# Causal attention layer followed by a routed mixture-of-experts feed-forward layer

A Trainium2 kernel in raw Bass, and a series of changes to it. Each change is traced through the code, then its result is given.

The kernel normalises all tokens, stores the transposed result in `xT`, and then walks over PAIRS pairs, each one batch and two heads. For every pair the sync engine loads weights and tokens into `wcur` and `xcur` and stacks the high and low parts of q and k, while the tensor engine forms scores, transposes, values and projections over 16 steps. The scalar engine takes exponentials and copies from PSUM, the vector engine computes maxima and denominators and adds projections into `stream`, and gpsimd scales `probs` by `rden`. A second phase runs over groups of four tiles through `all_groups`: routing, expert matmuls, and a store of `result` to `out`. Buffers alternate by parity, and counting semaphores with thresholds formed from the pair, step or group number order all engines.

## The inputs

The reference program's inputs, by name, type and shape:

~~~text
L0_attn_x: float32 [4, 1024, 128]
L0_attn_Wq: float32 [128, 1024]
L0_attn_Wkv: float32 [128, 2048]
L0_attn_Wo: float32 [1024, 128]
L0_attn_bo: float32 [128]
L0_ffn_gate_w: float32 [8, 128]
L0_ffn_correction_bias: float32 [8]
L0_ffn_Wg: float32 [8, 128, 64]
L0_ffn_Wu: float32 [8, 128, 64]
L0_ffn_Wd: float32 [8, 64, 128]
L0_ffn_Wg_s: float32 [128, 64]
L0_ffn_Wu_s: float32 [128, 64]
L0_ffn_Wd_s: float32 [64, 128]
~~~

## The kernel

This version passes the check below.

~~~python
from contextlib import ExitStack
import concourse.bass as bass
from concourse import mybir
from concourse.alu_op_type import AluOpType as ALU
F32 = mybir.dt.float32
F32R = mybir.dt.float32r
ACT = mybir.ActivationFunctionType
AX = mybir.AxisListType
P = 128
BANK = 512
LN_EPS = 1e-5
DEN_EPS = 1e-8
TOPK_EPS = 1e-20
ROUTED_SCALE = 2.5
TOPK, TOP_GROUPS = 4, 2
STEPS = 16
P_SLOTS = 8
PT_SLOTS = 4
LAG_T = 5
LAG_PV = 7
SHARED = {1: ("project", 0), 2: ("q", 0), 4: ("q", 1), 6: ("k", 0), 8: ("k", 1),
          10: ("project", 1), 12: ("v", 0), 14: ("v", 1)}
FILL = {("q", 0): 0, ("q", 1): 1, ("k", 0): 2, ("k", 1): 3, ("v", 0): 4, ("v", 1): 5}
FILLS = len(FILL)
SPLITS = 4
def groups_before(step):
    return sum(1 if s // 2 < 4 else 2 for s in range(step))
GROUPS = groups_before(STEPS)
def at_least(eng, sem, value):
    if isinstance(value, int) and value <= 0:
        return
    eng.wait_ge(sem, value)
def build(nc, x, Wq, Wkv, Wo, bo, gate_wT, bias, Wg, Wu, Wd, Wg_s, Wu_s, Wd_s, out):
    B, N, D = x.shape
    INNER = Wq.shape[1]
    DH = 64
    HP = INNER // P
    PAIRS = B * HP
    TB = N // P
    TILES = B * TB
    E, _, I = Wg.shape
    EI = E * I
    KD = EI // P
    NG = 4
    GS = E // NG
    QSCALE = float(DH) ** -0.5
    HALF = N // 2
    GT = HALF // P
    assert D == P and N == 2 * BANK and STEPS == 2 * TB and EI == BANK and HP == 8
    x_t = x.rearrange("b (t p) d -> p (b t) d", p=P)
    out_t = out.rearrange("b (t p) d -> p (b t) d", p=P)
    STACK_DMAS = 12
    Wo_t = Wo.rearrange("(k p) d -> p k d", p=P)
    Wd_t = Wd.rearrange("e i h -> (e i) h").rearrange("(k p) h -> p k h", p=P)
    ctx = ExitStack()
    with ctx:
        def sb(name, shape, dt=F32):
            return ctx.enter_context(nc.sbuf_tensor(name, shape, dt))
        def pb(name, shape):
            return ctx.enter_context(nc.psum_tensor(name, shape, F32))
        def sem(name):
            return ctx.enter_context(nc.semaphore(name))
        ident = sb("ident", [P, P])
        causal = sb("causal", [P, P])
        earlier = sb("earlier", [P, E, E])
        bo_all = sb("bo_all", [P, D])
        bias_all = sb("bias_all", [P, E])
        wo = sb("wo", [P, HP, D])
        wgate = sb("wgate", [P, E])
        wg = sb("wg", [P, EI])
        wu = sb("wu", [P, EI])
        wshared = sb("wshared", [P, 2 * I])
        wd = sb("wd", [P, KD + 1, D])
        stream = sb("stream", [P, TILES, D])
        xT = sb("xT", [P, B * N])
        stats = sb("stats", [P, TILES, 6])
        mean2 = sb("mean2", [P, TILES])
        mean = sb("mean", [P, TILES])
        diff = sb("diff", [P, TILES])
        var = sb("var", [P, TILES])
        m2 = sb("m2", [P, TILES])
        std = sb("std", [P, TILES])
        rstd = sb("rstd", [P, TILES])
        xcur = [sb(f"xcur{i}", [P, N]) for i in range(2)]
        wcur = [sb(f"wcur{i}", [P, 3, P]) for i in range(2)]
        q_high, q_low = sb("q_high", [P, N], F32R), sb("q_low", [P, N], F32R)
        k_high, k_low = sb("k_high", [P, N], F32R), sb("k_low", [P, N], F32R)
        q_stack = [sb(f"q_stack{i}", [P, 2, N], F32R) for i in range(2)]
        kh_stack = [sb(f"kh_stack{i}", [P, 2, N], F32R) for i in range(2)]
        kl_stack = [sb(f"kl_stack{i}", [P, 2, N], F32R) for i in range(2)]
        v = [sb(f"v{i}", [P, TB, P]) for i in range(2)]
        probs = [sb(f"probs{i}", [P, N]) for i in range(P_SLOTS)]
        probsT = [sb(f"probsT{i}", [P, N]) for i in range(PT_SLOTS)]
        heads = [sb(f"heads{i}", [P, N]) for i in range(2)]
        normed = probs[7][:].rearrange("p (t d) -> p t d", d=D)
        neg_max = sb("neg_max", [P, STEPS])
        den_left = sb("den_left", [P, STEPS])
        den_diag = sb("den_diag", [P, STEPS])
        den = sb("den", [P, STEPS])
        rden = sb("rden", [P, STEPS])
        ffn_in = [probsT[i][:, 0:GT * D].rearrange("p (t d) -> p t d", d=D) for i in range(2)]
        ffn_T = [probsT[2 + i][:, 0:GT * P] for i in range(2)]
        sig = [probs[i][:, 0:EI + I] for i in range(2)]
        act = [probs[2 + i][:, 0:EI + I] for i in range(2)]
        actT = [probs[4 + i][:, 0:(KD + 1) * P] for i in range(2)]
        result = [xcur[i][:, 0:GT * D] for i in range(2)]
        scores = [sb(f"scores{i}", [P, GT, E]) for i in range(2)]
        biased = sb("biased", [P, GT, E])
        group_score = sb("group_score", [P, GT, NG])
        tie_g, above_g = sb("tie_g", [P, GT, NG, NG]), sb("above_g", [P, GT, NG, NG])
        rank_g, keep_g = sb("rank_g", [P, GT, NG]), sb("keep_g", [P, GT, NG])
        choice = sb("choice", [P, GT, E])
        tie_e, above_e = sb("tie_e", [P, GT, E, E]), sb("above_e", [P, GT, E, E])
        rank_e, keep_e = sb("rank_e", [P, GT, E]), sb("keep_e", [P, GT, E])
        picked = sb("picked", [P, GT, E])
        total = sb("total", [P, GT])
        rtotal = sb("rtotal", [P, GT])
        weight = [sb(f"weight{i}", [P, GT, E]) for i in range(2)]
        s_ps = [pb(f"s_ps{i}", [P, N]) for i in range(2)]
        t_ps = [pb(f"t_ps{i}", [P, BANK]) for i in range(2)]
        o_ps = pb("o_ps", [P, BANK])
        m_ps = pb("m_ps", [P, BANK])
        sh_ps = [o_ps, m_ps]
        x_loaded = [sem(f"x_loaded{b}") for b in range(B)]
        w_loaded = sem("w_loaded")
        consts_set = sem("consts_set")
        consts_done = sem("consts_done")
        bo_added = sem("bo_added")
        stat_link = sem("stat_link")
        var_ready = sem("var_ready")
        std_ready = sem("std_ready")
        normed_ready = sem("normed_ready")
        normed_T = sem("normed_T")
        xT_ready = sem("xT_ready")
        pair_loaded = [sem(f"pair_loaded{i}") for i in range(2)]
        filled = sem("filled")
        act_took = sem("act_took")
        low_ready = sem("low_ready")
        stacked = sem("stacked")
        s_ready = sem("s_ready")
        max_ready = sem("max_ready")
        exp_done = sem("exp_done")
        diag_done = sem("diag_done")
        den_summed = sem("den_summed")
        rden_ready = sem("rden_ready")
        scaled = sem("scaled")
        t_ready = sem("t_ready")
        t_taken = sem("t_taken")
        pv_done = sem("pv_done")
        o_taken = sem("o_taken")
        projected = sem("projected")
        added = sem("added")
        f_normed = sem("f_normed")
        f_T = sem("f_T")
        f_T_taken = sem("f_T_taken")
        f_logits = sem("f_logits")
        f_scores = sem("f_scores")
        g_link = sem("g_link")
        f_rtotal = sem("f_rtotal")
        f_weight = sem("f_weight")
        f_up = sem("f_up")
        f_sig = sem("f_sig")
        f_sigw = sem("f_sigw")
        f_silu = sem("f_silu")
        f_act = sem("f_act")
        f_actT = sem("f_actT")
        f_actT_taken = sem("f_actT_taken")
        f_down = sem("f_down")
        f_result = sem("f_result")
        stored = sem("stored")
        block = ctx.enter_context(nc.Block())
        CONST_LOADS = 10
        LOADS = 4
        def half(c):
            return slice(c * HALF, (c + 1) * HALF)
        def tile_cols(t):
            return slice(t * P, (t + 1) * P)
        def all_pairs(eng, pair):
            pair(0, 0, True, False, True)
            with eng.Fori(0, (PAIRS - 2) // 2) as i:
                pair(i * 2 + 1, 1, True, True, True)
                pair(i * 2 + 2, 0, True, True, True)
            pair(PAIRS - 1, 1, True, True, False)
            pair(PAIRS, 0, False, True, False)
        def all_groups(eng, group):
            groups = TILES // GT
            group(-1, 1, False, False, True)
            group(0, 0, True, False, True)
            with eng.Fori(0, (groups - 2) // 2) as i:
                group(i * 2 + 1, 1, True, True, True)
                group(i * 2 + 2, 0, True, True, True)
            group(groups - 1, 1, True, True, False)
            group(groups, 0, False, True, False)
        def lagging(n, s, lag, cur, prev):
            u = s - lag
            if u >= 0:
                return (n, u, 0) if cur else None
            return (n - 1, u + STEPS, 1) if prev else None
        @block.sync
        def _(sp):
            for b in range(B):
                sp.dma_start(stream[:, b * TB:(b + 1) * TB, :],
                             x_t[:, b * TB:(b + 1) * TB, :]).then_inc(x_loaded[b], 16)
            sp.dma_start(bo_all[:], bo.partition_broadcast(P)).then_inc(w_loaded, 16)
            sp.dma_start(bias_all[:], bias.partition_broadcast(P)).then_inc(w_loaded, 16)
            sp.dma_start(wo[:], Wo_t).then_inc(w_loaded, 16)
            sp.dma_start(wgate[:], gate_wT).then_inc(w_loaded, 16)
            sp.dma_start(wg[:].rearrange("h (e i) -> h e i", e=E),
                         Wg.rearrange("e h i -> h e i")).then_inc(w_loaded, 16)
            sp.dma_start(wu[:].rearrange("h (e i) -> h e i", e=E),
                         Wu.rearrange("e h i -> h e i")).then_inc(w_loaded, 16)
            sp.dma_start(wshared[:, 0:I], Wg_s).then_inc(w_loaded, 16)
            sp.dma_start(wshared[:, I:2 * I], Wu_s).then_inc(w_loaded, 16)
            sp.dma_start(wd[:, 0:KD, :], Wd_t).then_inc(w_loaded, 16)
            sp.dma_start(wd[0:I, KD, :], Wd_s).then_inc(w_loaded, 16)
            def load(parity, c, token):
                sp.dma_start(wcur[parity][:, 0, :], Wq[:, bass.ds(c, P)]).then_inc(pair_loaded[parity], 16)
                sp.dma_start(wcur[parity][:, 1, :], Wkv[:, bass.ds(c, P)]).then_inc(pair_loaded[parity], 16)
                sp.dma_start(wcur[parity][:, 2, :],
                             Wkv[:, INNER:2 * INNER][:, bass.ds(c, P)]).then_inc(pair_loaded[parity], 16)
                sp.dma_start(xcur[parity][:], xT[:, bass.ds(token, N)]).then_inc(pair_loaded[parity], 16)
            def place(m):
                if isinstance(m, int):
                    return m % HP * P, m // HP * N
                return (m & (HP - 1)) * P, ((m >> 3) & (B - 1)) * N
            def stack_q(m, parity):
                for rows, part in ((0, q_high), (DH, q_low)):
                    for h in range(2):
                        sp.dma_start(q_stack[parity][rows:rows + DH, h, :].bitcast(F32),
                                     part[h * DH:(h + 1) * DH, :].bitcast(F32)).then_inc(stacked, 16)
            def stack_k(m, parity):
                for stack, part in ((kh_stack, k_high), (kl_stack, k_low)):
                    for rows in (0, DH):
                        for h in range(2):
                            sp.dma_start(stack[parity][rows:rows + DH, h, :].bitcast(F32),
                                         part[h * DH:(h + 1) * DH, :].bitcast(F32)).then_inc(stacked, 16)
            def prepare(m, parity):
                at_least(sp, low_ready, m * SPLITS + 2)
                stack_q(m, parity)
                at_least(sp, low_ready, m * SPLITS + SPLITS)
                stack_k(m, parity)
            sp.wait_ge(xT_ready, 2 * B)
            for m in range(2):
                load(m, *place(m))
            prepare(0, 0)
            def pair(n, parity, cur, prev, nxt):
                prepare(n + 1, 1 - parity)
                if not isinstance(n, int) or n + 2 < PAIRS:
                    load(parity, *place(n + 2))
            pair(0, 0, True, False, True)
            with sp.Fori(0, (PAIRS - 4) // 2) as i:
                pair(i * 2 + 1, 1, True, True, True)
                pair(i * 2 + 2, 0, True, True, True)
            pair(PAIRS - 3, 1, True, True, True)
            pair(PAIRS - 2, 0, True, True, True)
        @block.gpsimd
        def _(pool):
            nc.gpsimd.memset(ident[:], 0.0)
            nc.gpsimd.memset(causal[:], 1.0)
            nc.gpsimd.memset(earlier[:], 1.0).then_inc(consts_set, 1)
            pool.wait_ge(consts_set, 1)
            nc.gpsimd.affine_select(out=ident[:], in_=ident[:], compare_op=ALU.not_equal, fill=1.0,
                                    base=0, pattern=[[-1, P]], channel_multiplier=1)
            nc.gpsimd.affine_select(out=causal[:], in_=causal[:], compare_op=ALU.is_ge, fill=0.0,
                                    base=0, pattern=[[-1, P]], channel_multiplier=1)
            nc.gpsimd.affine_select(out=earlier[:], in_=earlier[:], compare_op=ALU.is_gt, fill=0.0,
                                    base=0, pattern=[[1, E], [-1, E]],
                                    channel_multiplier=0).then_inc(consts_done, 1)
            pool.wait_ge(w_loaded, CONST_LOADS * 16)
            for b in range(B):
                pool.wait_ge(normed_ready, 2 * b + 2)
                nc.gpsimd.tensor_tensor(
                    stream[:, b * TB:(b + 1) * TB, :], stream[:, b * TB:(b + 1) * TB, :],
                    bo_all[:].unsqueeze(1).to_broadcast([P, TB, D]), ALU.add).then_inc(bo_added, 1)
            def pair(n, parity, cur, prev, nxt):
                if not cur:
                    return
                for s in range(STEPS):
                    t, pr = s // 2, probs[s % P_SLOTS]
                    pool.wait_ge(rden_ready, n * STEPS + s + 1)
                    ins = nc.gpsimd.tensor_tensor(pr[:, 0:P], pr[:, 0:P],
                                                  rden[:, s:s + 1].to_broadcast([P, P]), ALU.mult)
                    if t > 0:
                        ins = nc.gpsimd.tensor_scalar(pr[:, P:(t + 1) * P], pr[:, P:(t + 1) * P],
                                                      rden[:, s:s + 1], 1.0, ALU.mult, ALU.mult)
                    ins.then_inc(scaled, 1)
            all_pairs(pool, pair)
            def weigh(g, par, j):
                n = g * GT + j
                pool.wait_ge(f_sig, n + 1)
                if j == 0:
                    pool.wait_ge(f_weight, g + 1)
                sg = sig[j % 2][:, 0:EI].rearrange("p (e i) -> p e i", e=E)
                nc.gpsimd.tensor_tensor(sg, sg, weight[par][:, j, :].unsqueeze(2).to_broadcast([P, E, I]),
                                        ALU.mult).then_inc(f_sigw, 1)
            with pool.Fori(0, B) as i:
                for par in range(2):
                    for j in range(GT):
                        weigh(i * 2 + par, par, j)
        @block.scalar
        def _(sc):
            sc.wait_ge(var_ready, 1)
            nc.scalar.activation(std[:], var[:], ACT.Sqrt).then_inc(std_ready, 1)
            with sc.Fori(0, B) as b:
                for c in range(2):
                    sc.wait_ge(normed_T, b * 2 + c + 1)
                    nc.scalar.copy(xT[:, bass.ds(b * N + c * HALF, HALF)], t_ps[c][:]).then_inc(xT_ready, 1)
            def take(m, parity, what, c):
                i = FILL[what, c]
                sc.wait_ge(filled, m * FILLS + i + 1)
                if what == "v":
                    if c == 0:
                        at_least(sc, pv_done, (m - 1) * TB)
                    nc.scalar.copy(v[parity][:, c * 4:(c + 1) * 4, :],
                                   m_ps[:].rearrange("p (t d) -> p t d", t=4)).then_inc(act_took, 1)
                    return
                if i == 0:
                    at_least(sc, stacked, m * STACK_DMAS * 16)
                high = q_high if what == "q" else k_high
                nc.scalar.activation(high[:, half(c)], m_ps[:], ACT.Copy,
                                     scale=QSCALE if what == "q" else 1.0).then_inc(act_took, 1)
            for what, c in FILL:
                take(0, 0, what, c)
            def exps(n, s):
                t, slot = s // 2, s % P_SLOTS
                if s >= P_SLOTS:
                    at_least(sc, t_ready, n * GROUPS + groups_before(s - P_SLOTS + 1))
                else:
                    at_least(sc, t_ready, (n - 1) * GROUPS + groups_before(s - P_SLOTS + 1 + STEPS))
                sc.wait_ge(max_ready, n * STEPS + s + 1)
                src, dst = s_ps[s % 2], probs[slot]
                if t > 0:
                    nc.scalar.activation(dst[:, 0:t * P], src[:, 0:t * P], ACT.Exp,
                                         bias=neg_max[:, s:s + 1], accum_out=den_left[:, s:s + 1])
                nc.scalar.activation(dst[:, tile_cols(t)], src[:, tile_cols(t)], ACT.Exp,
                                     bias=neg_max[:, s:s + 1]).then_inc(exp_done, 1)
            def take_T(n, u):
                t = u // 2
                at_least(sc, pv_done, n * TB + t - 1)
                for j0 in range(0, t + 1, 4):
                    k = min(4, t + 1 - j0)
                    g = groups_before(u) + j0 // 4
                    sc.wait_ge(t_ready, n * GROUPS + g + 1)
                    nc.scalar.copy(probsT[u % PT_SLOTS][:, j0 * P:(j0 + k) * P],
                                   t_ps[g % 2][:, 0:k * P]).then_inc(t_taken, 1)
            def pair(n, parity, cur, prev, nxt):
                for s in range(STEPS):
                    if cur:
                        exps(n, s)
                    late = lagging(n, s, LAG_T, cur, prev)
                    if late:
                        take_T(late[0], late[1])
                    if s in SHARED and nxt and SHARED[s][0] != "project":
                        take(n + 1, 1 - parity, *SHARED[s])
            all_pairs(sc, pair)
            sc.wait_ge(var_ready, 2)
            nc.scalar.activation(std[:], var[:], ACT.Sqrt).then_inc(std_ready, 1)
            def route_in(g, par):
                sc.wait_ge(f_T, g + 1)
                at_least(sc, f_up, (g - 1) * GT)
                nc.scalar.copy(ffn_T[par], t_ps[0][:]).then_inc(f_T_taken, 1)
                sc.wait_ge(f_logits, g + 1)
                at_least(sc, f_weight, g - 1)
                nc.scalar.activation(scores[par][:].rearrange("p t e -> p (t e)"),
                                     t_ps[1][:, 0:GT * E], ACT.Sigmoid).then_inc(f_scores, 1)
            def expert(g, par, j):
                n, k = g * GT + j, j % 2
                sc.wait_ge(f_up, n + 1)
                at_least(sc, f_silu, n - 1)
                nc.scalar.activation(sig[k][:, 0:EI], s_ps[k][:, 0:EI], ACT.Sigmoid)
                nc.scalar.activation(sig[k][:, EI:EI + I], sh_ps[k][:, 0:I],
                                     ACT.Sigmoid).then_inc(f_sig, 1)
            def expert_T(g, par, j):
                n, k = g * GT + j, j % 2
                at_least(sc, f_down, n - 1)
                sc.wait_ge(f_actT, n + 1)
                nc.scalar.copy(actT[k][:, 0:EI], t_ps[0][:])
                nc.scalar.copy(actT[k][0:I, EI:EI + P], t_ps[1][0:I, 0:P]).then_inc(f_actT_taken, 1)
            def group(g, par, cur, prev, nxt):
                if cur:
                    expert(g, par, 0)
                if prev:
                    expert_T(g - 1, 1 - par, GT - 1)
                if nxt:
                    route_in(g + 1, 1 - par)
                if cur:
                    for j in range(1, GT):
                        expert(g, par, j)
                        expert_T(g, par, j - 1)
                if prev:
                    store(g - 1, 1 - par)
            def store(g, par):
                sc.wait_ge(f_result, g * GT + GT)
                sc.dma_start(out_t[:, bass.ds(g * GT, GT), :],
                             result[par].rearrange("p (t d) -> p t d", d=D)).then_inc(stored, 16)
            all_groups(sc, group)
            sc.wait_ge(stored, TILES // GT * 16)
        @block.vector
        def _(dve):
            links = [0]
            def link(ins):
                links[0] += 1
                ins.then_inc(stat_link, 1)
                dve.wait_ge(stat_link, links[0])
            def spread():
                me, mo = stats[:, :, 1], stats[:, :, 4]
                nc.vector.tensor_tensor(mean2[:], me, mo, ALU.add)
                nc.vector.tensor_tensor(diff[:], me, mo, ALU.subtract)
                link(nc.vector.tensor_tensor(m2[:], stats[:, :, 2], stats[:, :, 5], ALU.add))
                nc.vector.tensor_scalar(mean[:], mean2[:], 0.5, None, ALU.mult)
                link(nc.vector.scalar_tensor_tensor(var[:], diff[:], 0.25, diff[:], ALU.mult, ALU.mult))
                link(nc.vector.scalar_tensor_tensor(var[:], m2[:], 1.0 / D, var[:], ALU.mult, ALU.add))
                nc.vector.tensor_scalar(var[:], var[:], LN_EPS, None, ALU.add).then_inc(var_ready, 1)
            def norm(dst, tile):
                return nc.vector.tensor_scalar(dst, stream[:, bass.ds(tile, 1), :],
                                               mean[:, bass.ds(tile, 1)], rstd[:, bass.ds(tile, 1)],
                                               ALU.subtract, ALU.mult)
            for b in range(B):
                dve.wait_ge(x_loaded[b], 16)
                for t in range(b * TB, (b + 1) * TB):
                    last = nc.vector.bn_stats(stats[:, t, :], stream[:, t, :])
            link(last)
            spread()
            dve.wait_ge(std_ready, 1)
            link(nc.vector.reciprocal(rstd[:], std[:]))
            for b in range(B):
                for c in range(2):
                    if b > 0:
                        dve.wait_ge(normed_T, 2 * b - 1 + c)
                    for t in range(4 * c, 4 * c + 4):
                        tile = b * TB + t
                        last = nc.vector.tensor_scalar(normed[:, t, :], stream[:, tile, :],
                                                       mean[:, tile:tile + 1], rstd[:, tile:tile + 1],
                                                       ALU.subtract, ALU.mult)
                    last.then_inc(normed_ready, 1)
            def low(m, what, c):
                dve.wait_ge(act_took, m * FILLS + FILL[what, c] + 1)
                high, rest = (q_high, q_low) if what == "q" else (k_high, k_low)
                nc.vector.scalar_tensor_tensor(
                    rest[:, half(c)], m_ps[:], QSCALE if what == "q" else 1.0,
                    high[:, half(c)].bitcast(F32), ALU.mult, ALU.subtract).then_inc(low_ready, 1)
            for what, c in FILL:
                if what != "v":
                    low(0, what, c)
            dve.wait_ge(consts_done, 1)
            dve.wait_ge(bo_added, B)
            def row_max(n, s):
                dve.wait_ge(s_ready, n * STEPS + s + 1)
                nc.vector.tensor_reduce(neg_max[:, s:s + 1], s_ps[s % 2][:], AX.X, ALU.max,
                                        negate=True).then_inc(max_ready, 1)
            def diagonal(n, s):
                dve.wait_ge(exp_done, n * STEPS + s + 1)
                blk = probs[s % P_SLOTS][:, tile_cols(s // 2)]
                nc.vector.scalar_tensor_tensor(blk, blk, 1.0, causal[:], ALU.mult, ALU.mult,
                                               accum_out=den_diag[:, s:s + 1]).then_inc(diag_done, 1)
            def denominator(n, s):
                dve.wait_ge(diag_done, n * STEPS + s + 1)
                if s // 2 > 0:
                    ins = nc.vector.tensor_scalar(den[:, s:s + 1], den_left[:, s:s + 1],
                                                  den_diag[:, s:s + 1], DEN_EPS, ALU.add, ALU.add)
                else:
                    ins = nc.vector.tensor_scalar(den[:, s:s + 1], den_diag[:, s:s + 1], DEN_EPS,
                                                  None, ALU.add)
                ins.then_inc(den_summed, 1)
            def invert(n, s):
                dve.wait_ge(den_summed, n * STEPS + s + 1)
                nc.vector.reciprocal(rden[:, s:s + 1], den[:, s:s + 1]).then_inc(rden_ready, 1)
            def take_heads(n, par, c):
                dve.wait_ge(pv_done, n * TB + 4 * (c + 1))
                if c == 0:
                    at_least(dve, projected, (n - 1) * 2)
                nc.vector.tensor_copy(heads[par][:, half(c)], o_ps[:]).then_inc(o_taken, 1)
            def add(n, c):
                dve.wait_ge(projected, n * 2 + c + 1)
                b = n // HP if isinstance(n, int) else (n >> 3) & (B - 1)
                dst = stream[:, bass.ds(b * TB + 4 * c, 4), :]
                nc.vector.tensor_tensor(dst, m_ps[:].rearrange("p (t d) -> p t d", t=4), dst,
                                        ALU.add).then_inc(added, 1)
            def pair(n, parity, cur, prev, nxt):
                for s in range(STEPS):
                    if cur:
                        row_max(n, s)
                    late = lagging(n, s, 2, cur, prev)
                    if late:
                        denominator(late[0], late[1])
                    late1 = lagging(n, s, 1, cur, prev)
                    if late1:
                        diagonal(late1[0], late1[1])
                    if late:
                        invert(late[0], late[1])
                    if prev and s in (2, 11):
                        add(n - 1, 0 if s == 2 else 1)
                    if nxt and s in (3, 5, 7, 9):
                        low(n + 1, *SHARED[s - 1])
                    if cur and s == 15:
                        take_heads(n, parity, 0)
                    if prev and s == 7:
                        take_heads(n - 1, 1 - parity, 1)
            all_pairs(dve, pair)
            dve.wait_ge(added, 2 * PAIRS)
            for t in range(TILES):
                last = nc.vector.bn_stats(stats[:, t, :], stream[:, t, :])
            link(last)
            spread()
            dve.wait_ge(std_ready, 2)
            link(nc.vector.reciprocal(rstd[:], std[:]))
            def norm_group(g, par):
                at_least(dve, f_T, g - 1)
                for j in range(GT):
                    tile = g * GT + j
                    if isinstance(tile, int):
                        src = stream[:, tile, :]
                        mu, rs = mean[:, tile:tile + 1], rstd[:, tile:tile + 1]
                    else:
                        src = stream[:, bass.ds(tile, 1), :].rearrange("p a d -> p (a d)")
                        mu, rs = mean[:, bass.ds(tile, 1)], rstd[:, bass.ds(tile, 1)]
                    last = nc.vector.tensor_scalar(ffn_in[par][:, j, :], src, mu, rs,
                                                   ALU.subtract, ALU.mult)
                last.then_inc(f_normed, 1)
            def route(g, par):
                ROUTE_LINKS = 15
                count = [0]
                def then(ins):
                    count[0] += 1
                    ins.then_inc(g_link, 1)
                    dve.wait_ge(g_link, g * ROUTE_LINKS + count[0])
                dve.wait_ge(f_scores, g + 1)
                sc_ = scores[par][:]
                then(nc.vector.tensor_tensor(biased[:], sc_,
                                             bias_all[:].unsqueeze(1).to_broadcast([P, GT, E]), ALU.add))
                pairs_ = biased[:].rearrange("p t (g s) -> p t g s", s=GS)
                then(nc.vector.tensor_tensor(group_score[:], pairs_[:, :, :, 0], pairs_[:, :, :, 1],
                                             ALU.add))
                def rank(values, n, tie, above, rank_, before):
                    other = values.unsqueeze(2).to_broadcast([P, GT, n, n])
                    own = values.unsqueeze(3).to_broadcast([P, GT, n, n])
                    nc.vector.tensor_tensor(above[:], other, own, ALU.is_gt)
                    then(nc.vector.tensor_tensor(tie[:], other, own, ALU.is_equal))
                    then(nc.vector.tensor_tensor(tie[:], tie[:],
                                                 before.unsqueeze(1).to_broadcast([P, GT, n, n]),
                                                 ALU.mult))
                    then(nc.vector.tensor_tensor(above[:], above[:], tie[:], ALU.add))
                    then(nc.vector.tensor_reduce(rank_[:], above[:], AX.X, ALU.add))
                rank(group_score[:], NG, tie_g, above_g, rank_g, earlier[:, 0:NG, 0:NG])
                then(nc.vector.tensor_scalar(keep_g[:], rank_g[:], float(TOP_GROUPS), None, ALU.is_lt))
                then(nc.vector.tensor_tensor(choice[:].rearrange("p t (g s) -> p t g s", s=GS), pairs_,
                                             keep_g[:].unsqueeze(3).to_broadcast([P, GT, NG, GS]),
                                             ALU.mult))
                rank(choice[:], E, tie_e, above_e, rank_e, earlier[:])
                then(nc.vector.scalar_tensor_tensor(picked[:], rank_e[:], float(TOPK), sc_, ALU.is_lt,
                                                    ALU.mult))
                then(nc.vector.tensor_reduce(total[:], picked[:], AX.X, ALU.add))
                nc.vector.tensor_scalar(total[:], total[:], TOPK_EPS, None, ALU.add).then_inc(g_link, 1)
                count[0] += 1
                dve.wait_ge(g_link, g * ROUTE_LINKS + count[0])
                assert count[0] == ROUTE_LINKS, count[0]
                nc.vector.reciprocal(rtotal[:], total[:]).then_inc(f_rtotal, 1)
                dve.wait_ge(f_rtotal, g + 1)
                at_least(dve, f_sigw, (g - 1) * GT)
                nc.vector.scalar_tensor_tensor(weight[par][:], picked[:], ROUTED_SCALE,
                                               rtotal[:].unsqueeze(2).to_broadcast([P, GT, E]),
                                               ALU.mult, ALU.mult).then_inc(f_weight, 1)
            def activate(g, par, j):
                n, k = g * GT + j, j % 2
                dve.wait_ge(f_sig, n + 1)
                dve.wait_ge(f_sigw, n + 1)
                at_least(dve, f_actT, n - 1)
                nc.vector.tensor_tensor(act[k][:, 0:EI], s_ps[k][:, 0:EI], sig[k][:, 0:EI], ALU.mult)
                nc.vector.tensor_tensor(act[k][:, EI:EI + I], sh_ps[k][:, 0:I],
                                        sig[k][:, EI:EI + I], ALU.mult).then_inc(f_silu, 1)
                dve.wait_ge(f_silu, n + 1)
                nc.vector.tensor_tensor(act[k][:, 0:EI], s_ps[k][:, EI:2 * EI], act[k][:, 0:EI], ALU.mult)
                nc.vector.tensor_tensor(act[k][:, EI:EI + I], sh_ps[k][:, I:2 * I],
                                        act[k][:, EI:EI + I], ALU.mult).then_inc(f_act, 1)
            def finish(g, par, j):
                n = g * GT + j
                dve.wait_ge(f_down, n + 1)
                if j == 0:
                    at_least(dve, stored, (g - 1) * 16)
                if isinstance(n, int):
                    src = stream[:, n, :]
                else:
                    src = stream[:, bass.ds(n, 1), :].rearrange("p a d -> p (a d)")
                nc.vector.tensor_tensor(result[par][:, tile_cols(j)], t_ps[1][:, P:2 * P], src, ALU.add)\
                    .then_inc(f_result, 1)
            def group(g, par, cur, prev, nxt):
                if cur:
                    activate(g, par, 0)
                if prev:
                    finish(g - 1, 1 - par, GT - 1)
                if nxt:
                    norm_group(g + 1, 1 - par)
                if cur:
                    activate(g, par, 1)
                    finish(g, par, 0)
                if nxt:
                    route(g + 1, 1 - par)
                if cur:
                    for j in range(2, GT):
                        activate(g, par, j)
                        finish(g, par, j - 1)
            all_groups(dve, group)
        @block.tensor
        def _(pe):
            pe.wait_ge(consts_done, 1)
            for b in range(B):
                for c in range(2):
                    pe.wait_ge(normed_ready, 2 * b + c + 1)
                    if b > 0:
                        pe.wait_ge(xT_ready, 2 * b - 1 + c)
                    for j in range(4):
                        last = nc.tensor.transpose(t_ps[c][:, tile_cols(j)], normed[:, 4 * c + j, :],
                                                   ident[:])
                    last.then_inc(normed_T, 1)
            def fill(m, parity, what, c):
                if what == "v":
                    for j in range(4):
                        last = nc.tensor.matmul(m_ps[:, tile_cols(j)], xcur[parity][:, tile_cols(4 * c + j)],
                                                wcur[parity][:, 2, :], start=True, stop=True)
                else:
                    last = nc.tensor.matmul(m_ps[:], wcur[parity][:, 0 if what == "q" else 1, :],
                                            xcur[parity][:, half(c)], start=True, stop=True)
                last.then_inc(filled, 1)
            pe.wait_ge(pair_loaded[0], LOADS * 16)
            for what, c in FILL:
                i = FILL[what, c]
                if 0 < i <= SPLITS:
                    pe.wait_ge(low_ready, i)
                elif i > SPLITS:
                    pe.wait_ge(act_took, i)
                fill(0, 0, what, c)
            def scores_of(n, parity, s):
                t, h = s // 2, s % 2
                if s == 0:
                    pe.wait_ge(stacked, (n * STACK_DMAS + STACK_DMAS) * 16)
                at_least(pe, exp_done, n * STEPS + s - 1)
                qs = q_stack[parity][:, h, tile_cols(t)]
                for c in range(2):
                    nc.tensor.matmul(s_ps[s % 2][:, half(c)], qs, kh_stack[parity][:, h, half(c)],
                                     start=True, stop=False)
                    last = nc.tensor.matmul(s_ps[s % 2][:, half(c)], qs, kl_stack[parity][:, h, half(c)],
                                            start=False, stop=True)
                last.then_inc(s_ready, 1)
            def transposes(n, u):
                pe.wait_ge(scaled, n * STEPS + u + 1)
                t = u // 2
                for j0 in range(0, t + 1, 4):
                    g = groups_before(u) + j0 // 4
                    at_least(pe, t_taken, n * GROUPS + g - 1)
                    for j in range(j0, min(j0 + 4, t + 1)):
                        last = nc.tensor.transpose(t_ps[g % 2][:, tile_cols(j - j0)],
                                                   probs[u % P_SLOTS][:, tile_cols(j)], ident[:])
                    last.then_inc(t_ready, 1)
            def values(n, parity, t):
                pe.wait_ge(t_taken, n * GROUPS + groups_before(2 * t + 2))
                if t == 0:
                    pe.wait_ge(act_took, n * FILLS + FILLS)
                if t % 4 == 0:
                    at_least(pe, o_taken, n * 2 + t // 4)
                for j in range(t + 1):
                    for h in range(2):
                        last = nc.tensor.matmul(
                            o_ps[h * DH:(h + 1) * DH, tile_cols(t % 4)], v[parity][:, j, h * DH:(h + 1) * DH],
                            probsT[(2 * t + h) % PT_SLOTS][:, tile_cols(j)], start=(j == 0), stop=(j == t))
                last.then_inc(pv_done, 1)
            def project(n, parity, c):
                pe.wait_ge(o_taken, n * 2 + c + 1)
                if isinstance(n, int):
                    w = wo[:, n % HP, :]
                else:
                    w = wo[:].rearrange("p k d -> p (k d)")[:, bass.ds((n & (HP - 1)) * D, D)]
                for j in range(4):
                    last = nc.tensor.matmul(m_ps[:, tile_cols(j)], heads[parity][:, tile_cols(4 * c + j)],
                                            w, start=True, stop=True)
                last.then_inc(projected, 1)
            def shared(n, parity, s, cur, prev, nxt):
                what, c = SHARED[s]
                if what == "project":
                    if not prev:
                        return
                    if c == 0 and cur:
                        pe.wait_ge(act_took, n * FILLS + FILLS)
                    elif c == 0:
                        pe.wait_ge(added, 2 * (n - 1))
                    elif nxt:
                        pe.wait_ge(low_ready, (n + 1) * SPLITS + SPLITS)
                    else:
                        pe.wait_ge(added, 2 * (n - 1) + 1)
                    project(n - 1, 1 - parity, c)
                    return
                if not nxt:
                    return
                i = FILL[what, c]
                if i == 0:
                    before = (n + 1) // 2 if isinstance(n, int) else (n + 1) >> 1
                    pe.wait_ge(pair_loaded[1 - parity], before * LOADS * 16 + LOADS * 16)
                    if prev:
                        pe.wait_ge(added, 2 * (n - 1) + 1)
                    else:
                        pe.wait_ge(act_took, (n + 1) * FILLS)
                elif i < SPLITS:
                    pe.wait_ge(low_ready, (n + 1) * SPLITS + i)
                elif i == SPLITS:
                    pe.wait_ge(low_ready, (n + 1) * SPLITS + SPLITS)
                    at_least(pe, added, 2 * n)
                else:
                    pe.wait_ge(act_took, (n + 1) * FILLS + i)
                fill(n + 1, 1 - parity, what, c)
            def pair(n, parity, cur, prev, nxt):
                for s in range(STEPS):
                    if cur:
                        scores_of(n, parity, s)
                    late = lagging(n, s, LAG_T, cur, prev)
                    if late:
                        transposes(late[0], late[1])
                    late = lagging(n, s, LAG_PV, cur, prev)
                    if late and late[1] % 2 == 1:
                        values(late[0], parity ^ late[2], late[1] // 2)
                    if s in SHARED:
                        shared(n, parity, s, cur, prev, nxt)
            all_pairs(pe, pair)
            def route_in(g, par):
                pe.wait_ge(f_normed, g + 1)
                at_least(pe, f_result, (g - 1) * GT)
                at_least(pe, f_actT_taken, (g - 1) * GT)
                for j in range(GT):
                    last = nc.tensor.transpose(t_ps[0][:, tile_cols(j)], ffn_in[par][:, j, :], ident[:])
                last.then_inc(f_T, 1)
                pe.wait_ge(f_T_taken, g + 1)
                for j in range(GT):
                    last = nc.tensor.matmul(t_ps[1][:, j * E:(j + 1) * E], ffn_T[par][:, tile_cols(j)],
                                            wgate[:], start=True, stop=True)
                last.then_inc(f_logits, 1)
            def up(g, par, j):
                n, k = g * GT + j, j % 2
                at_least(pe, f_act, n - 1)
                hT = ffn_T[par][:, tile_cols(j)]
                nc.tensor.matmul(s_ps[k][:, 0:EI], hT, wg[:], start=True, stop=True)
                nc.tensor.matmul(s_ps[k][:, EI:2 * EI], hT, wu[:], start=True, stop=True)
                nc.tensor.matmul(sh_ps[k][:, 0:2 * I], hT, wshared[:], start=True,
                                 stop=True).then_inc(f_up, 1)
            def down(g, j, scored):
                n, k = g * GT + j, j % 2
                pe.wait_ge(f_act, n + 1)
                at_least(pe, f_actT_taken, n)
                at_least(pe, f_result, n)
                at_least(pe, f_scores, scored)
                for b in range(KD):
                    nc.tensor.transpose(t_ps[0][:, tile_cols(b)], act[k][:, tile_cols(b)], ident[:])
                nc.tensor.transpose(t_ps[1][0:I, 0:P], act[k][:, EI:EI + I], ident[:])\
                    .then_inc(f_actT, 1)
                pe.wait_ge(f_actT_taken, n + 1)
                for b in range(KD):
                    nc.tensor.matmul(t_ps[1][:, P:2 * P], actT[k][:, tile_cols(b)], wd[:, b, :],
                                     start=(b == 0), stop=False)
                nc.tensor.matmul(t_ps[1][:, P:2 * P], actT[k][0:I, EI:EI + P], wd[0:I, KD, :],
                                 start=False, stop=True).then_inc(f_down, 1)
            def group(g, par, cur, prev, nxt):
                if cur:
                    up(g, par, 0)
                if prev:
                    down(g - 1, GT - 1, g + 1 if cur else g)
                if nxt:
                    route_in(g + 1, 1 - par)
                if cur:
                    for j in range(1, GT):
                        up(g, par, j)
                        down(g, j - 1, g + 2 if nxt else g + 1)
            all_groups(pe, group)
_INS = ["L0_attn_x", "L0_attn_Wq", "L0_attn_Wkv", "L0_attn_Wo", "L0_attn_bo", "L0_ffn_gate_w",
        "L0_ffn_correction_bias", "L0_ffn_Wg", "L0_ffn_Wu", "L0_ffn_Wd", "L0_ffn_Wg_s",
        "L0_ffn_Wu_s", "L0_ffn_Wd_s"]
def kernel(**inputs):
    import concourse.bacc as bacc
    import numpy as np
    from concourse.bass_utils import run_bass_kernel_spmd
    nc = bacc.Bacc("TRN2", target_bir_lowering=False, num_devices=1)
    arrays, args = {}, []
    for name in _INS:
        a = np.asarray(inputs[name])
        if name == "L0_ffn_gate_w":
            a = a.T
        a = np.ascontiguousarray(a)
        arrays[f"in_{name}"] = a
        args.append(nc.dram_tensor(f"in_{name}", a.shape, mybir.dt.from_np(a.dtype),
                                   kind="ExternalInput").ap())
    out = nc.dram_tensor("out", inputs["L0_attn_x"].shape, F32, kind="ExternalOutput").ap()
    build(nc, *args, out)
    r = run_bass_kernel_spmd(nc, [arrays], core_ids=[0])
    return r.results[0]["out"]
~~~

## The check

Each version is built for the chip and then run in the instruction-level simulator with its race detector on. The run must end, and the outputs must be finite and agree with the reference within bounds. A version can fail by a data race (a PSUM bank conflict among them), a semaphore race, a deadlock, NaN or inf, wrong values, a read of memory that it has not written, or a refusal by the build. The simulator fills memory that was never written with NaN and refuses most reads of bytes that still belong to an earlier tile.

## Change 1, to the kernel above

~~~diff
--- before.py
+++ after.py
@@ -467,8 +467,6 @@
                 nc.vector.reciprocal(rden[:, s:s + 1], den[:, s:s + 1]).then_inc(rden_ready, 1)
             def take_heads(n, par, c):
                 dve.wait_ge(pv_done, n * TB + 4 * (c + 1))
-                if c == 0:
-                    at_least(dve, projected, (n - 1) * 2)
                 nc.vector.tensor_copy(heads[par][:, half(c)], o_ps[:]).then_inc(o_taken, 1)
             def add(n, c):
                 dve.wait_ge(projected, n * 2 + c + 1)
~~~

The change removes from take_heads the vector engine's wait on projected that preceded the copy of o_ps into the first half of heads[par]. Two things are to be checked: whether project(n - 2, ...) has finished reading heads[par] before take_heads(n, par, 0) overwrites it, and whether the waits that remain on the vector engine order both halves of that copy after those reads.

`project(n - 2, ...)` is issued in the tensor engine's pair n - 1 and reads the `heads` buffer of pair n's parity. Each call ends in `last.then_inc(projected, 1)`, two calls per pair, and matmuls complete in program order, so 2(n - 1) on `projected` means both halves of pair n - 2 have been read. In pair n the vector engine calls `add(n - 1, 1)` at step 11. Its `dve.wait_ge(projected, n * 2 + c + 1)` then asks for 2(n - 1) + 2 = 2n, which is more. `take_heads(n, parity, 0)` follows at step 15 of the same pair, so the reads are over.

The second half of pair n is copied at step 7 of pair n + 1, later in the same instruction stream and behind the same wait, and `projected` only rises. Pair 0 has `prev` false and runs no `add`, but nothing has read `heads[0]` yet. Pair 1 writes `heads[1]` for the first time. The `pv_done` wait for `o_ps` stands before both copies.

Verdict: it passes the check.

Result: the version passed the check.

## Change 2, to the kernel above

~~~diff
--- before.py
+++ after.py
@@ -132,7 +132,7 @@
         normed_ready = sem("normed_ready")
         normed_T = sem("normed_T")
         xT_ready = sem("xT_ready")
-        pair_loaded = [sem(f"pair_loaded{i}") for i in range(2)]
+        pair_loaded = sem("pair_loaded")
         filled = sem("filled")
         act_took = sem("act_took")
         low_ready = sem("low_ready")
@@ -214,11 +214,11 @@
             sp.dma_start(wd[:, 0:KD, :], Wd_t).then_inc(w_loaded, 16)
             sp.dma_start(wd[0:I, KD, :], Wd_s).then_inc(w_loaded, 16)
             def load(parity, c, token):
-                sp.dma_start(wcur[parity][:, 0, :], Wq[:, bass.ds(c, P)]).then_inc(pair_loaded[parity], 16)
-                sp.dma_start(wcur[parity][:, 1, :], Wkv[:, bass.ds(c, P)]).then_inc(pair_loaded[parity], 16)
+                sp.dma_start(wcur[parity][:, 0, :], Wq[:, bass.ds(c, P)]).then_inc(pair_loaded, 16)
+                sp.dma_start(wcur[parity][:, 1, :], Wkv[:, bass.ds(c, P)]).then_inc(pair_loaded, 16)
                 sp.dma_start(wcur[parity][:, 2, :],
-                             Wkv[:, INNER:2 * INNER][:, bass.ds(c, P)]).then_inc(pair_loaded[parity], 16)
-                sp.dma_start(xcur[parity][:], xT[:, bass.ds(token, N)]).then_inc(pair_loaded[parity], 16)
+                             Wkv[:, INNER:2 * INNER][:, bass.ds(c, P)]).then_inc(pair_loaded, 16)
+                sp.dma_start(xcur[parity][:], xT[:, bass.ds(token, N)]).then_inc(pair_loaded, 16)
             def place(m):
                 if isinstance(m, int):
                     return m % HP * P, m // HP * N
@@ -272,18 +272,22 @@
                 nc.gpsimd.tensor_tensor(
                     stream[:, b * TB:(b + 1) * TB, :], stream[:, b * TB:(b + 1) * TB, :],
                     bo_all[:].unsqueeze(1).to_broadcast([P, TB, D]), ALU.add).then_inc(bo_added, 1)
+            made = pool.alloc_register("made")
             def pair(n, parity, cur, prev, nxt):
                 if not cur:
                     return
+                if not isinstance(n, int):
+                    pool.reg_mov(made, n * STEPS + 1)
                 for s in range(STEPS):
-                    t, pr = s // 2, probs[s % P_SLOTS]
-                    pool.wait_ge(rden_ready, n * STEPS + s + 1)
-                    ins = nc.gpsimd.tensor_tensor(pr[:, 0:P], pr[:, 0:P],
-                                                  rden[:, s:s + 1].to_broadcast([P, P]), ALU.mult)
-                    if t > 0:
-                        ins = nc.gpsimd.tensor_scalar(pr[:, P:(t + 1) * P], pr[:, P:(t + 1) * P],
-                                                      rden[:, s:s + 1], 1.0, ALU.mult, ALU.mult)
-                    ins.then_inc(scaled, 1)
+                    w = (s // 2 + 1) * P
+                    pr = probs[s % P_SLOTS]
+                    if isinstance(n, int):
+                        pool.wait_ge(rden_ready, n * STEPS + s + 1)
+                    else:
+                        pool.wait_ge(rden_ready, made)
+                        pool.reg_add(made, made, 1)
+                    nc.gpsimd.tensor_scalar(pr[:, 0:w], pr[:, 0:w], rden[:, s:s + 1], 1.0,
+                                            ALU.mult, ALU.mult).then_inc(scaled, 1)
             all_pairs(pool, pair)
             def weigh(g, par, j):
                 n = g * GT + j
@@ -621,7 +625,7 @@
                     last = nc.tensor.matmul(m_ps[:], wcur[parity][:, 0 if what == "q" else 1, :],
                                             xcur[parity][:, half(c)], start=True, stop=True)
                 last.then_inc(filled, 1)
-            pe.wait_ge(pair_loaded[0], LOADS * 16)
+            pe.wait_ge(pair_loaded, LOADS * 16)
             for what, c in FILL:
                 i = FILL[what, c]
                 if 0 < i <= SPLITS:
@@ -692,8 +696,7 @@
                     return
                 i = FILL[what, c]
                 if i == 0:
-                    before = (n + 1) // 2 if isinstance(n, int) else (n + 1) >> 1
-                    pe.wait_ge(pair_loaded[1 - parity], before * LOADS * 16 + LOADS * 16)
+                    pe.wait_ge(pair_loaded, (n + 1) * LOADS * 16 + LOADS * 16)
                     if prev:
                         pe.wait_ge(added, 2 * (n - 1) + 1)
                     else:
~~~

The change counts all pair loads on one semaphore, pair_loaded, and scales each probs slot with one tensor_scalar whose wait value in the loop is held in the register made. Two things are to be checked: whether each wait on pair_loaded implies that all four loads of its own pair have landed, and whether made equals n * STEPS + s + 1 at every wait on rden_ready.

`for m in range(2):` issues the loads of pairs 0 and 1 with no wait between them: eight DMAs, each adding 16 to `pair_loaded`, 128 in all. The tensor engine's `pe.wait_ge(pair_loaded, LOADS * 16)` asks for 64, and `fill(0, 0, what, c)` then reads `wcur[0]` and `xcur[0]`. The Trainium skill's page "DMA: Bandwidth & Descriptors" states that completion is not FIFO per issuing engine and that DMAs in flight on one semaphore fill each other's counts. The three weight loads of pair 0 give 48, and increments of the load of `wcur[1][:, 0, :]` from engines that are ahead can stand in for missing ones of `xcur[0]`. The wait can then pass at 64 while `xcur[0]` is still being written, so the first matmul can read stale tokens. Later waits ask for all loads issued by then, since `load` for pair n + 2 follows `prepare(n + 1, 1 - parity)`.

`pool.reg_mov(made, n * STEPS + 1)` opens each looped pair, and there every wait is followed by `pool.reg_add(made, made, 1)`. Step s therefore waits for n * STEPS + s + 1, which is right. The first wait on `pair_loaded` remains a semaphore race.

Verdict: it fails with a semaphore race.

Result: the version failed with a semaphore race.

~~~text
SemaphoreRace: PE (I-3064) waits for semaphore $114 pair_loaded >= 64, which can be met by SP (I-67) (incremented it to 16), SP (I-68) (incremented it to 32), SP (I-69) (incremented it to 48), SP (I-70) (incremented it to 64) and also by SP (I-71) (incremented it to 80), SP (I-72) (incremented it to 96), SP (I-73) (incremented it to 112), SP (I-74) (incremented it to 128): on hardware the wait may pass after either.
~~~

## Change 3, to the kernel above

~~~diff
--- before.py
+++ after.py
@@ -132,7 +132,7 @@
         normed_ready = sem("normed_ready")
         normed_T = sem("normed_T")
         xT_ready = sem("xT_ready")
-        pair_loaded = [sem(f"pair_loaded{i}") for i in range(2)]
+        pair_loaded = sem("pair_loaded")
         filled = sem("filled")
         act_took = sem("act_took")
         low_ready = sem("low_ready")
@@ -214,11 +214,11 @@
             sp.dma_start(wd[:, 0:KD, :], Wd_t).then_inc(w_loaded, 16)
             sp.dma_start(wd[0:I, KD, :], Wd_s).then_inc(w_loaded, 16)
             def load(parity, c, token):
-                sp.dma_start(wcur[parity][:, 0, :], Wq[:, bass.ds(c, P)]).then_inc(pair_loaded[parity], 16)
-                sp.dma_start(wcur[parity][:, 1, :], Wkv[:, bass.ds(c, P)]).then_inc(pair_loaded[parity], 16)
+                sp.dma_start(wcur[parity][:, 0, :], Wq[:, bass.ds(c, P)]).then_inc(pair_loaded, 16)
+                sp.dma_start(wcur[parity][:, 1, :], Wkv[:, bass.ds(c, P)]).then_inc(pair_loaded, 16)
                 sp.dma_start(wcur[parity][:, 2, :],
-                             Wkv[:, INNER:2 * INNER][:, bass.ds(c, P)]).then_inc(pair_loaded[parity], 16)
-                sp.dma_start(xcur[parity][:], xT[:, bass.ds(token, N)]).then_inc(pair_loaded[parity], 16)
+                             Wkv[:, INNER:2 * INNER][:, bass.ds(c, P)]).then_inc(pair_loaded, 16)
+                sp.dma_start(xcur[parity][:], xT[:, bass.ds(token, N)]).then_inc(pair_loaded, 16)
             def place(m):
                 if isinstance(m, int):
                     return m % HP * P, m // HP * N
@@ -272,6 +272,7 @@
                 nc.gpsimd.tensor_tensor(
                     stream[:, b * TB:(b + 1) * TB, :], stream[:, b * TB:(b + 1) * TB, :],
                     bo_all[:].unsqueeze(1).to_broadcast([P, TB, D]), ALU.add).then_inc(bo_added, 1)
+            made = pool.alloc_register("made")
             def pair(n, parity, cur, prev, nxt):
                 if not cur:
                     return
@@ -621,7 +622,7 @@
                     last = nc.tensor.matmul(m_ps[:], wcur[parity][:, 0 if what == "q" else 1, :],
                                             xcur[parity][:, half(c)], start=True, stop=True)
                 last.then_inc(filled, 1)
-            pe.wait_ge(pair_loaded[0], LOADS * 16)
+            pe.wait_ge(pair_loaded, LOADS * 16)
             for what, c in FILL:
                 i = FILL[what, c]
                 if 0 < i <= SPLITS:
@@ -692,8 +693,7 @@
                     return
                 i = FILL[what, c]
                 if i == 0:
-                    before = (n + 1) // 2 if isinstance(n, int) else (n + 1) >> 1
-                    pe.wait_ge(pair_loaded[1 - parity], before * LOADS * 16 + LOADS * 16)
+                    pe.wait_ge(pair_loaded, (n + 1) * LOADS * 16 + LOADS * 16)
                     if prev:
                         pe.wait_ge(added, 2 * (n - 1) + 1)
                     else:
~~~

The change replaces the two pair_loaded semaphores by one that counts the loads of every pair, and allocates a register, made. Two things are to be checked: whether the first wait for LOADS * 16 implies that wcur[0] and xcur[0] are fully loaded, and whether the wait in shared for (n + 1) * LOADS * 16 + LOADS * 16 implies the same for pair n + 1.

`load` starts four DMAs, and `for m in range(2):` calls it for pairs 0 and 1 without a wait between the calls. All eight raise the one `pair_loaded`, to 128 in total. Before the first `fill`, `pe.wait_ge(pair_loaded, LOADS * 16)` asks for 64. A DMA's 16 increments come from up to sixteen engines that finish independently, and the Trainium skill's page "DMA: Bandwidth & Descriptors" gives no order between two DMAs of one issuing engine. If engines that are ahead have already added increments of pair 1's loads while another is still writing `xcur[0]`, the count can reach 64 with `xcur[0]` incomplete. The matmul into `m_ps` then reads tokens that have not landed, so 64 does not identify pair 0's loads.

The wait in `shared` asks for (n + 2) * 64. The sync engine issues the loads of pair n + 2 only after `prepare(n + 1, 1 - parity)` has seen `low_ready` at (n + 1) * SPLITS + SPLITS, which needs fills issued after this very wait. At most the loads of n + 2 pairs have been issued by then, so that threshold is the full total and holds. The register `made` is used nowhere. The first wait is a semaphore race.

Verdict: it fails with a semaphore race.

Result: the version failed with a semaphore race.

~~~text
SemaphoreRace: PE (I-3146) waits for semaphore $114 pair_loaded >= 64, which can be met by SP (I-67) (incremented it to 16), SP (I-68) (incremented it to 32), SP (I-69) (incremented it to 48), SP (I-70) (incremented it to 64) and also by SP (I-71) (incremented it to 80), SP (I-72) (incremented it to 96), SP (I-73) (incremented it to 112), SP (I-74) (incremented it to 128): on hardware the wait may pass after either.
~~~

## Change 4, to the kernel above

~~~diff
--- before.py
+++ after.py
@@ -186,9 +186,11 @@
             groups = TILES // GT
             group(-1, 1, False, False, True)
             group(0, 0, True, False, True)
-            with eng.Fori(0, (groups - 2) // 2) as i:
-                group(i * 2 + 1, 1, True, True, True)
+            group(1, 1, True, True, True)
+            with eng.Fori(0, (groups - 4) // 2) as i:
                 group(i * 2 + 2, 0, True, True, True)
+                group(i * 2 + 3, 1, True, True, True)
+            group(groups - 2, 0, True, True, True)
             group(groups - 1, 1, True, True, False)
             group(groups, 0, False, True, False)
         def lagging(n, s, lag, cur, prev):
~~~

The change takes group 1 and group groups - 2 out of the Fori loop in all_groups and pairs the remaining groups from an even start. Two things are to be checked: whether each group from -1 to groups is issued once, in order and with its own parity, and whether the waits and slices formed from an integer g equal those formed from the loop register.

`groups = TILES // GT` is 2B, an even number, because `TILES` is 8B and `GT` is 4. The calls now issue -1, 0 and 1, then 2 to groups - 3 as `i * 2 + 2` and `i * 2 + 3`, then groups - 2, groups - 1 and groups. With four batches the loop makes two trips and the explicit calls are -1, 0, 1, 6, 7 and 8; each further batch adds one trip. Every g occurs once and in order, even with parity 0 and odd with parity 1. The scalar, vector and tensor engines share `all_groups`, and gpsimd's `i * 2 + par` still covers 0 to 2B - 1.

For group 1, `finish` forms a `stored` threshold of 0, which `at_least` drops; a register holding 0 would pass at once. `norm_group(2, 0)` takes `stream[:, tile, :]` for tiles 8 to 11, the same [P, D] columns that `bass.ds(tile, 1)` with its rearrange names. `finish`, called in group 1 for n = 3 to 6, does likewise. `route` waits on g * 15 + count in both forms, and `k = j % 2` does not involve g.

Verdict: it passes the check.

Result: the version passed the check.

## Change 5, to the kernel above

~~~diff
--- before.py
+++ after.py
@@ -272,18 +272,22 @@
                 nc.gpsimd.tensor_tensor(
                     stream[:, b * TB:(b + 1) * TB, :], stream[:, b * TB:(b + 1) * TB, :],
                     bo_all[:].unsqueeze(1).to_broadcast([P, TB, D]), ALU.add).then_inc(bo_added, 1)
+            made = pool.alloc_register("made")
             def pair(n, parity, cur, prev, nxt):
                 if not cur:
                     return
+                if not isinstance(n, int):
+                    pool.reg_mov(made, n * STEPS + 1)
                 for s in range(STEPS):
-                    t, pr = s // 2, probs[s % P_SLOTS]
-                    pool.wait_ge(rden_ready, n * STEPS + s + 1)
-                    ins = nc.gpsimd.tensor_tensor(pr[:, 0:P], pr[:, 0:P],
-                                                  rden[:, s:s + 1].to_broadcast([P, P]), ALU.mult)
-                    if t > 0:
-                        ins = nc.gpsimd.tensor_scalar(pr[:, P:(t + 1) * P], pr[:, P:(t + 1) * P],
-                                                      rden[:, s:s + 1], 1.0, ALU.mult, ALU.mult)
-                    ins.then_inc(scaled, 1)
+                    w = (s // 2 + 1) * P
+                    pr = probs[s % P_SLOTS]
+                    if isinstance(n, int):
+                        pool.wait_ge(rden_ready, n * STEPS + s + 1)
+                    else:
+                        pool.wait_ge(rden_ready, made)
+                        pool.reg_add(made, made, 1)
+                    nc.gpsimd.tensor_scalar(pr[:, 0:w], pr[:, 0:w], rden[:, s:s + 1], 1.0,
+                                            ALU.mult, ALU.mult).then_inc(scaled, 1)
             all_pairs(pool, pair)
             def weigh(g, par, j):
                 n = g * GT + j
~~~

The change scales each probs slot on gpsimd with one tensor_scalar in place of two instructions, and inside the loop takes the wait value from the register made. Two things are to be checked: whether made holds n * STEPS + s + 1 at each wait on rden_ready, and whether scaled rises once per step, after all columns 0:w of the slot are scaled.

`pool.reg_mov(made, n * STEPS + 1)` runs at the head of each pair whose n is a loop value. Step 0 waits for that number, and `pool.reg_add(made, made, 1)` stands behind every wait, so step s waits for n * STEPS + 1 + s. The loop body holds two pairs, and each sets `made` afresh, so the 16 additions of one pair never reach the next. Pairs 0 and PAIRS - 1 have an integer n and keep the printed expression; the closing call with `cur` false returns before any wait.

Each step now issues one `tensor_scalar` over `pr[:, 0:w]` with w = (s // 2 + 1) * 128 and raises `scaled` by 1. `transposes(n, u)` waits for n * STEPS + u + 1 and reads `tile_cols(j)` for j from 0 to u // 2, which is exactly columns 0:w. The Trainium skill's page "GPSIMD Engine Reference" states that an instruction completes when all eight cores have finished and the writes have landed. The increment therefore covers all of columns 0:w, and the second factor, 1.0, leaves the products unchanged.

Verdict: it passes the check.

Result: the version passed the check.
